# A change to a kernel

A Trainium2 kernel in raw Bass for eight cores. Each change is traced through the code before it is run; then its result is given, and at the end why.

## The inputs

From the reference program:

~~~python
kernel_name = 'mk_hybrid_d1_jaxref_r8_25d5ce'
~~~

The reference program's inputs, by name, type and shape, before any split over the cores:

~~~text
L0_attn_a_x: float32 [2, 1024, 128]
L0_attn_a_w_qkv: float32 [8, 16, 48]
L0_attn_a_w_proj: float32 [8, 16, 16]
L0_attn_a_b_proj: float32 [128]
L0_attn_b_ln1_g: float32 [128]
L0_attn_b_ln1_b: float32 [128]
L0_attn_b_w_qkv: float32 [128, 384]
L0_attn_b_b_qkv: float32 [384]
L0_attn_b_w_out: float32 [128, 128]
L0_attn_b_b_out: float32 [128]
L0_attn_b_ln2_g: float32 [128]
L0_attn_b_ln2_b: float32 [128]
L0_attn_b_w1: float32 [128, 512]
L0_attn_b_b1: float32 [512]
L0_attn_b_w2: float32 [512, 128]
L0_attn_b_b2: float32 [128]
L0_ffn_router_w: float32 [8, 128]
L0_ffn_w1: float32 [8, 512, 128]
L0_ffn_b1: float32 [8, 512]
L0_ffn_w2: float32 [8, 128, 512]
L0_ffn_b2: float32 [8, 128]
~~~

## The kernel

This version passes the check below. Parts that the changes do not touch are left out, as marked.

~~~python
from contextlib import ExitStack
import numpy as np
import concourse.bass as bass
from concourse import mybir
F32 = mybir.dt.float32
F32R = mybir.dt.float32r
BF16 = mybir.dt.bfloat16
ALU = mybir.AluOpType
ACT = mybir.ActivationFunctionType
AX = mybir.AxisListType.X
P = 128
B, N, CORES = 2, 1024, 8
OWN = B * N // CORES
BK = 64
TQ = OWN + BK
NT = N // P
H, D = 16, 8
SCALE = float(D) ** -0.5
EPS = 1e-5
PAIRS, QUADS = H // 2, H // 4
E, FF = 8, 512
LATE_EXPERTS = 2
FC = FF // P
WINDOWS = OWN // BK
K_PARTS = (0, 0, 0, 1, 1, 2)
Q_PARTS = (0, 1, 2, 0, 1, 0)
NR = len(K_PARTS)
PAIR_ROWS = 2 * D
STACK = NR * PAIR_ROWS
MAX_PARTS = 2
MAXROWS = slice(STACK, STACK + MAX_PARTS)
OWN_AT = BK
COLS0 = ((0, OWN_AT, P), (1, OWN_AT + P, P), (2, 0, BK))
# ... lines 34 to 40 stand in the diff
LN1G, LN1B, LN2G, LN2B, BQ, BKC, B1C = 0, 1, 2, 3, 4, 5, 6
STEPS = NT
ON_CHIP = 4
THROUGH_DRAM = ((ON_CHIP, PAIRS),)
STACKS_IN = 16 * 6
MAX_AT = ((1, 4, 7, 11, 14), (2, 4, 8, 12, 14))
TURN_AT = (12, 11)
VALUES_AT = ((0, 5, 8, 12), (3, 6, 10, 11))
NORM_AT = 15
AHEAD_OF = ((1, 3), (1, 4), (2, 0), (2, 1), (2, 2))
FIRST_PAIR = {2: [("max", 1, 2)], 3: [("v", 0)], 4: [("max", 1, 3)], 6: [("max", 1, 4)], 8: [("v", 1)],
# ... lines 52 to 74 left out
AHEAD = [("max", 0, 0), ("max", 0, 1), ("all_k", 1), ("all_q",), ("less_k", 1, 0), ("less_k", 1, 1), ("max", 0, 2),
         ("less_q", 1), ("less_k", 2, 0), ("less_k", 2, 1), ("max", 0, 3), ("less_q", 2), ("max", 0, 4),
         ("stack",), ("turn", 0), ("max", 1, 0), ("max", 1, 1)]
MAIN = AHEAD + [x for p in range(PAIRS) for i in range(2 * STEPS) for x in extras(p, i)]
SLOTTED = [x for x in MAIN if x[0] in ("max", "turn", "norm", "kstack", "qstack")]
# ... lines 80 to 83 left out
def offsets(sizes):
    at, found = 0, {}
    for name, n in sizes.items():
        found[name] = (at, at + n)
        at += n
    return found, at
def build(nc, dram, out):
    with ExitStack() as ctx:
        def sb(name, shape, dt=F32, stack=ctx):
            return stack.enter_context(nc.sbuf_tensor(name, shape, dt))
        sems = {}
        def S(name):
            if name not in sems:
                sems[name] = ctx.enter_context(nc.semaphore(name))
            return sems[name]
        def packed(name, sizes, dt):
            found, total = offsets(sizes)
            whole = sb(name, [P, total], dt)
            return whole, {k: whole[:, a:b] for k, (a, b) in found.items()}
        first, c1 = packed("first", FIRST, F32)
        later, c2 = packed("later", LATER, F32)
        halves, c3 = packed("halves", HALVES, BF16)
        second, c4 = packed("second", SECOND, F32)
        selects, c5 = packed("selects", SELECTS, BF16)
# ... lines 108 to 114 stand in the diff
        identb, less = c3["identb"], c3["less"]
        lessk, lessq = (c3[k].rearrange("p (s m) -> p s m", s=2) for k in ("lessk", "lessq"))
        selk, selq = (c3[k].rearrange("p (s m) -> p s m", s=3) for k in ("selk", "selq"))
        SELK, SELQ = ({1: first_sel} | {p: c5[f"{name}{p}"].rearrange("p (s m) -> p s m", s=3) for p in range(2, ON_CHIP)}
                      for name, first_sel in (("selk", selk), ("selq", selq)))
        causal = c3["causal"]
        tri = c3["tri"].rearrange("p (a b) -> p a b", a=E)
        b2 = sb("b2", [E, P])
        X = sb("X", [P, NT, P])
        XN = sb("XN", [P, NT, P])
        HN = sb("HN", [P, 3, P])
        rs = sb("rs", [P, 3, H])
# ... lines 127 to 133 left out
        hbk = sb("hbk", [P, 1])
        hbv = sb("hbv", [P, P])
        warmth = sb("warmth", [P, 512], BF16)
        XT = sb("XT", [P, N])
# ... lines 138 to 140 left out
        with ExitStack() as one:
            KA = sb("KA", [P, PAIRS, N], BF16, one)
            QZ = sb("QZ", [P, PAIRS, 2, TQ], BF16, one)
            QH = sb("QH", [P, PAIRS, 2, BK], BF16, one)
            Vs = sb("Vs", [P, NT, H, D + 1], F32, one)
# ... lines 146 to 156 left out
        with ExitStack() as two:
            XH = sb("XH", [P, TQ], F32R, two)
            XL = sb("XL", [P, TQ], F32R, two)
            CB = sb("CB", [P, E, TQ], F32, two)
            L = sb("L", [P, 3, E], F32, two)
            beats = sb("beats", [P, 3, E, E], BF16, two)
            ties = sb("ties", [P, 3, E, E], BF16, two)
            rank = sb("rank", [P, 3, E], F32, two)
            lmax = sb("lmax", [P, 3], F32, two)
            apart = sb("apart", [P, 3], F32, two)
            ratios = sb("ratios", [P, 3], F32, two)
            comb = sb("comb", [P, 3, E], F32, two)
            cres = sb("cres", [P, 3, E], F32, two)
            combT = sb("combT", [E, TQ], F32, two)
            yw = [sb(f"yw{j}", [P, TQ], F32, two) for j in range(2)]
            acc = sb("acc", [P, TQ], F32, two)
            with ExitStack() as hidden:
# ... lines 174 to 183 stand in the diff
            OTb = sb("OTb", [P, 2, QUADS, P], F32, two)
            Gb = sb("Gb", [P, FC, OWN], F32, two)
        ps = ctx.enter_context(nc.psum_tensor("ps", [P, 8, 512], F32))
        SB, OB, MB = (0, 1, 2), 3, (4, 6)
        LAST = (6, 5, 7)
        BACK = (0, 6, 3)
        UB, YB, CBB, TB = (0, 1, 2, 3), (4, 5, 6, 7), 6, 7
        REST = slice(ON_CHIP * PAIR_ROWS, P)
        kst = nc.dram_tensor("kst", (3, PAIR_ROWS, PAIRS - ON_CHIP, N), BF16, kind="Internal").ap()
        qst = nc.dram_tensor("qst", (3, PAIR_ROWS, PAIRS - ON_CHIP, 2 * TQ), BF16, kind="Internal").ap()
        block = ctx.enter_context(nc.Block())
        LATE_TURNS = 2 * WINDOWS - 2
        WITH_HALO, ALONE = ((0, P), (1, P), (2, BK)), ((0, P), (1, P))
        NORM_TILES = dict(na=tuple((t, P) for t in range(NT)), n0=WITH_HALO, nb=WITH_HALO,
# ... lines 198 to 209 left out
        def norm_apply(ve, tag, x, dst, i, rstd_count):
            t, n = NORM_TILES[tag][i]
            ve.wait_ge(S("norm_rstd"), rstd_count)
            nc.vector.tensor_scalar(dst[0:n, t, :], x[0:n, t, :], mv[0:n, t, 0:1], rstd[0:n, t:t + 1],
                                    ALU.subtract, ALU.mult).then_inc(S(f"{tag}_normed"), 1)
        def of_x(t, n):
            return X[0:n, t, :]
        SUMS = dict(n0=(2, 4, 1), nb=(0, 1, 2), nb2=(0, 1), n1=(4, 5))
        def sums(tag):
            return lambda t, n: ps[0:n, SUMS[tag][t], 0:P]
        def put_residual(tag, src, t, n):
            nc.tensor.matmul(sums(tag)(t, n), ident[0:n, 0:n], src[0:n, t, :], start=True, stop=False, skip_group_check=True)
# ... lines 222 to 225 left out
        RSTD_AT = dict(na=0, n0=2, nb=3, nb2=5, n1=6)
# ... lines 227 to 237 left out
        def norm_guard(ve, lo, hi, moments, to, scale, eps):
            ve.wait_ge(S("norm_moments"), moments)
            nc.vector.tensor_scalar(to[:, lo:hi], mv[:, lo:hi, 1], scale, eps, ALU.mult, ALU.add).then_inc(S("norm_guarded"), 1)
# ... lines 241 to 243 left out
        def keep_warm(n, bank=5):
            for _ in range(n):
                nc.tensor.matmul(ps[:, bank, :], warmth[:, 0:P], warmth[:, :], start=True, stop=True)
        def turn(pe, src, cols, bank, normed):
            for i, (t, at, n) in enumerate(cols):
                pe.wait_ge(S(normed), i + 1)
                last = nc.tensor.transpose(ps[:, bank, at:at + n], src[0:n, t, :], ident[0:n, 0:n])
# ... lines 251 to 261 left out
        class Mixture:
            def __init__(self, m, number, cols, residual, normed, warm):
                self.m, self.r, self.cols, self.residual, self.normed, self.warm = m, number, cols, residual, normed, warm
                self.n = sum(n for _, _, n in cols)
# ... lines 266 to 270 left out
            def tensor(self, pe):
                n, e0 = self.n, self.e0
                def up(e):
                    for f in range(FC):
                        w = slice(f * P, (f + 1) * P)
                        if e:
                            pe.wait_ge(S("gelu_out"), FC * (e0 + e - 1) + f + 1)
# ... lines 278 to 283 left out
                        if (e, f) == COMBINE_AT:
                            pe.wait_ge(self.sem("weights"), 1)
                            for t, at, k in self.cols:
                                last = nc.tensor.transpose(ps[0:E, TB, at:at + k], comb[0:k, t, :], ident[0:k, 0:k])
                            last.then_inc(self.sem("combT_full"), 1)
                def down(e):
# ... lines 290 to 294 left out
                    def product(f, a, g, k):
                        return nc.tensor.matmul(y, a[:, e, 1, f * P:(f + 1) * P], g[e % 2][:, f, 0:n],
                                                start=(f == 0 and k == 0), stop=(f == FC - 1 and k == 2))
# ... lines 298 to 316 left out
                pe.wait_ge(S(self.residual), len(self.cols))
                for t, at, k in self.cols:
                    last = nc.tensor.transpose(ps[:, YB[0], at:at + k], X[0:k, t, :], ident[0:k, 0:k])
                last.then_inc(S("residual_turned"), 1)
                keep_warm(*self.warm)
                for i, (t, at, k) in enumerate(self.cols):
                    pe.wait_ge(S(self.normed), i + 1)
                    for bank in (CBB, TB):
                        last = nc.tensor.transpose(ps[:, bank, at:at + k], XN[0:k, t, :], ident[0:k, 0:k])
# ... lines 326 to 328 left out
                for t, at, k in self.cols:
                    last = nc.tensor.matmul(ps[0:k, CBB, t * E:(t + 1) * E], XT[:, at:at + k], rw, start=True, stop=True)
# ... lines 331 to 342 left out
                pe.wait_ge(S("gelu_out"), FC * (e0 + E))
                pe.wait_ge(self.sem("acc"), E - 1)
                for t, at, k in self.cols:
                    nc.tensor.matmul(sums("nb")(t, k), acc[:, at:at + k], ident, start=True, stop=False, skip_group_check=True)
                pe.wait_ge(S("y_weighed"), e0 + E)
                for t, at, k in self.cols:
                    nc.tensor.matmul(sums("nb")(t, k), yw[(E - 1) % 2][:, at:at + k], ident, start=False, stop=True,
                                     skip_group_check=True).then_inc(self.sem("y_turned"), 1)
            def scalar(self, act):
# ... lines 352 to 356 left out
                def gelu(e, f):
                    act.wait_ge(S("up_done"), FC * (e0 + e) + f + 1)
                    if e >= 2 and f == 0:
                        act.wait_ge(S("g_low"), 2 * (e0 + e) - 2)
                    nc.scalar.activation(G[e % 2][:, f, 0:n], ps[:, UB[f], 0:n], ACT.Gelu,
                                         bias=b1e[:, e, f:f + 1]).then_inc(S("gelu_out"), 1)
                def high(e, half):
                    f = 2 * half
                    act.wait_ge(S("gelu_out"), FC * (e0 + e) + f + 2)
# ... lines 366 to 369 left out
                for e in range(E):
                    for f in range(FC):
# ... lines 372 to 378 left out
            def vector(self, ve):
                n, e0 = self.n, self.e0
                ve.wait_ge(self.sem("turned"), 1)
                nc.vector.tensor_copy(XT[:, 0:n], ps[:, CBB, 0:n]).then_inc(self.sem("xt"), 1)
                ve.wait_ge(self.sem("xt"), 1)
                ve.wait_ge(self.sem("xh"), 1)
                nc.vector.tensor_tensor(XL[:, 0:n], XT[:, 0:n], XH[:, 0:n], ALU.subtract).then_inc(self.sem("xl"), 1)
                def high(e):
                    if e >= 2:
                        ve.wait_ge(S("down_done"), e0 + e - 1)
                    ve.wait_ge(S("gelu_out"), FC * (e0 + e) + 2)
                    nc.vector.tensor_copy(GH[e % 2][:, 0:2, 0:n], G[e % 2][:, 0:2, 0:n]).then_inc(S("g_high_first"), 1)
                def low(e, half):
                    f = slice(2 * half, 2 * half + 2)
# ... lines 393 to 402 left out
                def weigh(e):
# ... lines 404 to 407 left out
                    nc.vector.tensor_tensor(yw[e % 2][:, 0:n], ps[:, YB[e % len(YB)], 0:n], CB[:, e, 0:n], ALU.mult)\
# ... lines 409 to 412 left out
                for e in range(2, E):
# ... lines 414 to 418 left out
                    if e == 2:
                        ve.wait_ge(self.sem("bias_full"), 1)
                        ve.wait_ge(self.sem("xh"), 1)
                        nc.vector.tensor_tensor(acc[:, 0:n], acc[:, 0:n], ps[:, CBB, 0:n], ALU.add).then_inc(self.sem("acc0"), 1)
# ... lines 423 to 427 left out
            def route(self, ve, first_half, second_half):
# ... lines 429 to 434 left out
                nt = len(self.cols)
                ve.wait_ge(S("l_clear"), 1)
                ve.wait_ge(self.sem("logits"), 1)
                for t, _, k in self.cols:
# ... lines 439 to 441 left out
                mine = l.unsqueeze(3).broadcast_to([P, nt, E, E])
                theirs = l.unsqueeze(2).broadcast_to([P, nt, E, E])
                ve.wait_ge(done, filled)
                tied = step(nc.vector.tensor_tensor(tie, theirs, mine, ALU.is_equal))
                highest = step(nc.vector.tensor_reduce(lmax[:, 0:nt], l, AX, ALU.max))
                beaten = step(nc.vector.tensor_tensor(beat, theirs, mine, ALU.is_gt))
                ve.wait_ge(done, tied)
                lower = step(nc.vector.tensor_tensor(tie, tie, tri.unsqueeze(1).broadcast_to([P, nt, E, E]), ALU.mult))
                ve.wait_ge(done, highest)
                step(nc.vector.tensor_tensor(cres[:, 0:nt, :], l,
                                             lmax[:, 0:nt].unsqueeze(2).broadcast_to([P, nt, E]), ALU.subtract))
                ve.wait_ge(done, lower)
                beaten = step(nc.vector.tensor_tensor(beat, beat, tie, ALU.add))
                first_half[0]()
                ve.wait_ge(done, beaten)
                ranked = step(nc.vector.tensor_reduce(rank[:, 0:nt, :], beat, AX, ALU.add))
# ... lines 458 to 460 left out
                chosen = step(nc.vector.scalar_tensor_tensor(c, r, 1.0, cres[:, 0:nt, :], ALU.is_equal, ALU.mult))
                ve.wait_ge(done, chosen)
                apart_at = step(nc.vector.tensor_reduce(apart[:, 0:nt], c, AX, ALU.add))
# ... lines 464 to 467 left out
                total = step(nc.vector.tensor_scalar(lmax[:, 0:nt], ratio, 1.0, None, ALU.add))
                second = step(nc.vector.scalar_tensor_tensor(c, r, 1.0, ratio.unsqueeze(2).broadcast_to([P, nt, E]),
                                                             ALU.is_equal, ALU.mult))
# ... lines 471 to 473 left out
                both = step(nc.vector.scalar_tensor_tensor(c, r, 0.0, c, ALU.is_equal, ALU.add))
                ve.wait_ge(done, inverse)
                ve.wait_ge(done, both)
                nc.vector.tensor_tensor(c, c, lmax[:, 0:nt].unsqueeze(2).broadcast_to([P, nt, E]), ALU.mult)\
                  .then_inc(self.sem("weights"), 1)
            def sync(self, sp):
# ... lines 480 to 483 left out
                sp.dma_start(CB[:, :, 0:self.n], combs.unsqueeze(0).broadcast_to([P, E, self.n])).then_inc(self.sem("cb_in"), 16)
            def gpsimd(self, g):
                n, nt = self.n, len(self.cols)
# ... lines 487 to 490 left out
                for e in range(E - 1):
# ... lines 492 to 494 left out
                    nc.gpsimd.tensor_tensor(acc[:, 0:n], acc[:, 0:n], yw[e % 2][:, 0:n], ALU.add).then_inc(self.sem("acc"), 1)
# ... lines 496 to 498 left out
        def _(sp):
# ... lines 500 to 516 left out
            for a, b in THROUGH_DRAM:
                row = 0
                for part, groups in ((0, 3), (1, 2), (2, 1)):
                    rows = PAIR_ROWS * groups
                    sp.dma_start(KA[row:row + rows, a:b, :].rearrange("r a t -> r (a t)"),
                                 kst[part, :, a - ON_CHIP:b - ON_CHIP, :].rearrange("q a t -> q (a t)").unsqueeze(0)
                                 .broadcast_to([groups, PAIR_ROWS, (b - a) * N])).then_inc(S(f"stacks_in{a}"), 16)
# ... lines 524 to 545 left out
        def _(g):
            nc.gpsimd.memset(mhalf[:, :], -0.5).then_inc(S("consts_set"), 1)
            nc.gpsimd.memset(euler[:, :], float(np.e)).then_inc(S("consts_set"), 1)
# ... lines 549 to 551 left out
            nc.gpsimd.memset(Vs[:, :, :, D:D + 1], 1.0).then_inc(S("vs_set"), 1)
            def split_weights(e):
                g.wait_ge(S(f"w_in{e % 2}"), 16 * (e // 2 + 1))
                for i in range(4):
                    c = (slice(None), i // 2, slice(256 * (i % 2), 256 * (i % 2) + 256))
# ... lines 557 to 561 left out
            g.wait_ge(S("vs_set"), 1)
            nc.gpsimd.tensor_tensor(hbk[:, :], colb[:, BKC:BKC + 1], hm[:, 0:1], ALU.mult).then_inc(S("hbk_set"), 1)
            nc.gpsimd.tensor_scalar(hbv[:, :], bvb, hm[:, 1:2], None, ALU.mult).then_inc(S("hbv_set"), 1)
            for t, n in ((0, P), (1, P), (2, BK)):
                nc.gpsimd.tensor_tensor(X[0:n, t, :], X[0:n, t, :], bpa[0:n, :], ALU.add).then_inc(S("x_biased"), 1)
            for e in range(E - LATE_EXPERTS):
                split_weights(e)
            norm_power(g, 0, 3, RSTD_AT["n0"] + 1, rstd)
            nc.gpsimd.memset(L[:, :, :], 0.0).then_inc(S("l_clear"), 1)
            mix0.gpsimd(g)
# ... lines 572 to 585 stand in the diff
                v = Vb[:, w0:w1, :, 0:D]
                nc.gpsimd.tensor_tensor(v, v, bias.rearrange("p (h d) -> p h d", h=H).unsqueeze(1)
                                        .broadcast_to([P, w1 - w0, H, D]), ALU.add).then_inc(S("vb_out"), 1)
            g.wait_ge(S("m0_x"), 2)
            g.wait_ge(S("norm_rstd"), RSTD_AT["nb"] + 2)
            for t, n in ALONE:
                nc.gpsimd.tensor_scalar(XN[0:n, t, :], X[0:n, t, :], mv[0:n, t, 0:1], rstd[0:n, t:t + 1],
                                        ALU.subtract, ALU.mult).then_inc(S("nb_normed"), 1)
            g.wait_ge(S("nb_normed"), 2)
            nc.gpsimd.tensor_tensor(XN[:, 0:2, :], XN[:, 0:2, :], bob.unsqueeze(1).broadcast_to([P, 2, P]),
                                    ALU.add).then_inc(S("xn_biased"), 1)
            norm_power(g, 0, 2, RSTD_AT["nb2"] + 1, rstd)
            g.wait_ge(S("nb2_normed"), 2)
            nc.gpsimd.tensor_tensor(XN[:, 0:2, :], XN[:, 0:2, :], b2b.unsqueeze(1).broadcast_to([P, 2, P]),
                                    ALU.add).then_inc(S("xn_biased"), 1)
            g.wait_ge(S("xn_biased"), 2)
            nc.gpsimd.tensor_tensor(X[:, 0:2, :], X[:, 0:2, :], XN[:, 0:2, :], ALU.add).then_inc(S("x_plus"), 1)
# ... lines 603 to 605 left out
        def _(act):
            act.wait_ge(S("first_in"), 16)
            nc.scalar.activation(wq0, wq0, ACT.Copy, scale=SCALE).then_inc(S("wq0_scaled"), 1)
            act.wait_ge(S("second_in"), 16)
            nc.scalar.activation(wq, wq, ACT.Copy, scale=SCALE).then_inc(S("wq_scaled"), 1)
            act.wait_ge(S("na_turned"), 1)
            nc.scalar.activation(XT[:, 0:512], ps[:, 0, :], ACT.Copy).then_inc(S("xt_first"), 1)
            for stage in range(3):
                for i in range(2):
                    c = slice(512 * i, 512 * i + 512)
# ... lines 616 to 640 left out
            def v_out(i):
                act.wait_ge(S("vs_set"), 1)
                act.wait_ge(S("a_v"), i + 1)
                nc.scalar.activation(Vs[:, 4 * i:4 * i + 4, :, 0:D].rearrange("p m h d -> p (m h) d"),
                                     ps[:, OB, :].rearrange("p (m d) -> p m d", d=D), ACT.Copy).then_inc(S("v_out"), 1)
            def turned(p):
# ... lines 647 to 650 left out
                nc.scalar.activation(QZ[MAXROWS, p, :, 0:BK],
# ... lines 652 to 679 left out
            for t, at, n in COLS0:
                act.wait_ge(S("pv_done"), STEPS * QUADS)
                nc.scalar.activation(OT[:, QUADS - 1, at:at + n], ps[:, OB, at:at + n], ACT.Copy).then_inc(S("o_out"), 1)
            for t, at, n in COLS0:
                act.wait_ge(S("o_back"), t + 1)
                nc.scalar.activation(XT[:, at:at + n], ps[:, BACK[t], 0:n], ACT.Copy).then_inc(S("o_xt"), 1)
            nc.scalar.activation(warm[:, :], mhalf[:, 0:1], ACT.Gelu)
            copy_sums(act, "n0", X, "x1")
            mix0.scalar(act)
            nc.scalar.activation(warm[:, :], mhalf[:, 0:1], ACT.Exp)
            copy_sums(act, "nb", X, "m0_x")
            act.wait_ge(S("b_turned"), 1)
            nc.scalar.activation(XT[:, 0:TQ], ps[:, TB, 0:TQ], ACT.Identity, bias=colb[:, LN1B:LN1B + 1],
# ... lines 693 to 704 stand in the diff
            def b_pt(u):
                act.wait_ge(S("b_pturned"), u + 1)
                if u >= 4:
                    act.wait_ge(S("b_pv"), u - 3)
                nc.scalar.activation(PT[u % 4][:, :, :], ps[:, 4 + u % 2, :].rearrange("p (a n) -> p a n", a=4),
                                     ACT.Copy).then_inc(S("b_pt"), 1)
            def b_xt(t):
                act.wait_ge(S("ob_back"), t + 1)
                nc.scalar.activation(XT[:, t * P:(t + 1) * P], ps[:, 2 + t, 0:P], ACT.Copy).then_inc(S("ob_xt"), 1)
            def b_out(u):
                act.wait_ge(S("b_pv"), u + 1)
                w, i = u // 2, u % 2
                at = BK * (w % 2)
                nc.scalar.activation(OTb[:, w // 2, 2 * i:2 * i + 2, at:at + BK],
                                     ps[:, 6 + i, 0:2 * BK].rearrange("p (q n) -> p q n", q=2),
# ... lines 720 to 723 left out
            for w0, w1, scale in ((0, 1, hm[:, 1:2]), (1, WINDOWS, 1.0)):
                nc.scalar.activation(Vb[:, w0:w1, :, 0:D].rearrange("p w h d -> p (w h) d"),
                                     ps[:, 6, w0 * P:w1 * P].rearrange("p (m d) -> p m d", d=D), ACT.Copy,
                                     scale=scale).then_inc(S("vb_scaled"), 1)
            b_exp(1)
            for u in range(2 * WINDOWS):
                if u < LATE_TURNS:
                    b_pt(u)
                if u + 2 < 2 * WINDOWS:
# ... lines 733 to 735 left out
            b_out(2 * WINDOWS - 1)
# ... lines 737 to 741 left out
            nc.scalar.activation(XT[:, 0:OWN], ps[:, TB, 0:OWN], ACT.Identity, bias=colb[:, LN2B:LN2B + 1],
                                 scale=colb[:, LN2G:LN2G + 1]).then_inc(S("b2_xt"), 1)
            for f in range(FC):
                act.wait_ge(S("mlp_up"), f + 1)
                nc.scalar.activation(Gb[:, f, :], ps[:, f, 0:OWN], ACT.Gelu, bias=colb[:, B1C + f:B1C + f + 1])\
# ... lines 747 to 753 left out
        def _(ve):
# ... lines 755 to 769 left out
            nc.vector.tensor_copy(XT[:, 512:1024], ps[:, 1, :]).then_inc(S("xt_second"), 1)
# ... lines 771 to 775 left out
            def gather_halo(a, b):
                nc.vector.tensor_copy(QH[0:STACK, a:b, :, :], QZ[0:STACK, a:b, :, 0:BK]).then_inc(S("qh_out"), 1)
# ... lines 778 to 789 left out
            def head_norm(q, bank):
                ve.wait_ge(S("o_turned"), q + 1)
                for t0, t1, n in ((0, 2, P), (2, 3, BK)):
                    o = ps[0:n, bank, t0 * P:t1 * P].rearrange("p (t h c) -> p t h c", t=t1 - t0, h=4)
                    r = rs[0:n, t0:t1, 4 * q:4 * q + 4]
                    nc.vector.reciprocal(r, o[:, :, :, D]).then_inc(S("rs_ready"), 1)
                for i, (t0, t1, n) in enumerate(((0, 2, P), (2, 3, BK))):
# ... lines 797 to 799 left out
                    nc.vector.tensor_tensor(
                        HN[0:n, t0:t1, 32 * q:32 * q + 32].rearrange("p t (h d) -> p t h d", h=4), o[:, :, :, 0:D],
                        r.unsqueeze(3).broadcast_to([n, t1 - t0, 4, D]), ALU.mult).then_inc(S("o_normed"), 1)
            seen = 0
            for item in SLOTTED:
                bank = MB[slot_of(item)]
                if item[0] == "max":
# ... lines 807 to 818 left out
                    nc.vector.tensor_reduce(mx[:, p % 2, c:c + 1], ps[:, bank:bank + 2, :].rearrange("p a n -> p (a n)"),
                                            AX, ALU.max, negate=True).then_inc(S("max_done"), 1)
# ... lines 821 to 833 left out
            for t, _, n in COLS0:
                ve.wait_ge(S("o_turned"), QUADS + t)
                nc.vector.reciprocal(rs[0:n, t, 4 * QUADS - 4:4 * QUADS],
                                     ps[0:n, LAST[t], 0:P].rearrange("p (h c) -> p h c", h=4)[:, :, D]).then_inc(S("rs_ready"), 1)
            for t, _, n in COLS0:
                ve.wait_ge(S("rs_ready"), 2 * QUADS - 1 + t)
                nc.vector.tensor_tensor(
                    HN[0:n, t, P - 32:P].rearrange("p (h d) -> p h d", h=4),
                    ps[0:n, LAST[t], 0:P].rearrange("p (h c) -> p h c", h=4)[:, :, 0:D],
                    rs[0:n, t, 4 * QUADS - 4:4 * QUADS].unsqueeze(2).broadcast_to([n, 4, D]), ALU.mult).then_inc(S("o_normed"), 1)
            norm_vector(ve, "n0", X, XN, "a_projected", "x1")
            mix0.vector(ve)
            for i in range(3):
                ve.wait_ge(S("m0_y_turned"), i + 1)
                norm_moments(ve, "nb", sums("nb"), i)
            for i in range(3):
                norm_aggregate(ve, "nb", i)
            norm_guard(ve, 0, 3, norm_at["nb"] + 3, rstd2, 1.0 + EPS, EPS * EPS)
            norm_guard(ve, 0, 3, norm_at["nb"] + 3, rstd, 1.0, EPS)
            ve.wait_ge(S("norm_rstd"), RSTD_AT["nb"] + 1)
            for t, n in WITH_HALO:
                ve.wait_ge(S("m0_x"), t + 1)
# ... lines 856 to 881 stand in the diff
                nc.vector.reciprocal(rs[:, t, :], o[:, :, D]).then_inc(S("b_inverse"), 1)
                ve.wait_ge(S("b_inverse"), t + 1)
                nc.vector.tensor_tensor(HN[:, t, :].rearrange("p (h d) -> p h d", h=H), o[:, :, 0:D],
                                        rs[:, t, :].unsqueeze(2).broadcast_to([P, H, D]), ALU.mult).then_inc(S("ob_normed"), 1)
            def b_pt(u):
                ve.wait_ge(S("b_pturned"), u + 1)
                ve.wait_ge(S("b_pv"), u - 3)
                nc.vector.tensor_copy(PT[u % 4][:, :, :], ps[:, 4 + u % 2, :].rearrange("p (a n) -> p a n", a=4))\
                  .then_inc(S("b_pt_late"), 1)
            for u in range(2 * WINDOWS):
                b_max(u)
                b_shift(u)
            for t, u in enumerate(range(LATE_TURNS, 2 * WINDOWS)):
# ... lines 895 to 900 left out
        def _(pe):
# ... lines 902 to 908 left out
            halo_and_rest = ps[:, 0:2, :].rearrange("p b n -> p (b n)")[:, 0:2 * TQ].rearrange("p (a n) -> p a n", a=2)[:, :, 0:BK]
            nc.tensor.transpose(halo_and_rest, XN[:, 2, :], ident)
            nc.tensor.transpose(ps[:, 0, TQ + BK:512], XN[:, 3, :], ident).then_inc(S("na_turned"), 1)
# ... lines 912 to 915 left out
            def first_of_k(i):
                pe.wait_ge(S(("xt_first", "xt_second")[i]), 1)
                nc.tensor.matmul(ps[0:STACK, 2 + i, :], wk0, XT[:, 512 * i:512 * i + 512], start=True, stop=True)\
                  .then_inc(S("k0_ready"), 1)
            def first_of_q(j):
                pe.wait_ge(S("wq0_scaled"), 1)
                nc.tensor.matmul(ps[0:STACK, 4 + j, 0:TQ], wq0[:, j, :], XT[:, 0:TQ], start=True, stop=True).then_inc(S("q0_ready"), 1)
            def less_k0(stage, i):
                pe.wait_ge(S("k0_copied"), 2 * (stage - 1) + i + 1)
                nc.tensor.matmul(ps[0:STACK, 2 + i, :], lessk[0:STACK, stage - 1, :],
                                 first_k[0:STACK, stage - 1, 512 * i:512 * i + 512],
                                 start=False, stop=True, skip_group_check=True).then_inc(S("k0_ready"), 1)
            def less_q0(stage, j):
                pe.wait_ge(S("q0_copied"), 2 * (stage - 1) + j + 1)
                nc.tensor.matmul(ps[0:STACK, 4 + j, 0:TQ], lessq[0:STACK, stage - 1, :], first_q[0:STACK, stage - 1, j, :],
                                 start=False, stop=True, skip_group_check=True).then_inc(S("q0_ready"), 1)
# ... lines 932 to 944 left out
            def do_all_k(i):
                nc.tensor.matmul(ps[:, i, :], wk, XT[:, 512 * i:512 * i + 512], start=True, stop=True).then_inc(S("k_ready"), 1)
            def do_all_q():
                pe.wait_ge(S("wq_scaled"), 1)
                pe.wait_ge(S("k0_copied"), 6)
                for j in range(2):
                    last = nc.tensor.matmul(ps[:, 2 + j, 0:TQ], wq[:, j * P:(j + 1) * P], XT[:, 0:TQ], start=True, stop=True)
                last.then_inc(S("q_ready"), 1)
            def do_less_k(stage, i):
                pe.wait_ge(S(f"k_copied{i}"), stage)
                nc.tensor.matmul(ps[:, i, :], less, partk[:, stage - 1, 512 * i:512 * i + 512],
                                 start=False, stop=True, skip_group_check=True).then_inc(S("k_ready"), 1)
            def do_less_q(stage):
                pe.wait_ge(S("q_copied"), stage)
                for j in range(2):
                    last = nc.tensor.matmul(ps[:, 2 + j, 0:TQ], less, partq[:, stage - 1, j, :],
                                            start=False, stop=True, skip_group_check=True)
# ... lines 962 to 975 left out
            def do_v(i):
                if i:
                    pe.wait_ge(S("v_out"), 1)
                for t in range(4):
                    m = 4 * i + t
                    last = nc.tensor.matmul(ps[:, OB, t * P:(t + 1) * P], XT[:, m * P:(m + 1) * P], wv, start=True, stop=True)
                last.then_inc(S("a_v"), 1)
            do_all_k(0)
            def slot_free(item):
                at = SLOTTED.index(item)
                if at < 2:
                    return
                before = SLOTTED[at - 2]
# ... lines 989 to 998 left out
            def do_max(p, c):
# ... lines 1000 to 1010 left out
                if c < 4:
                    at = OWN_AT + P * (c % 2)
                    q = QZ[0:STACK, p, c // 2, at:at + P]
# ... lines 1014 to 1020 left out
            def do_turn(p):
# ... lines 1022 to 1024 left out
                for c in range(5):
                    o = ps[MAXROWS, bank, c * P:(c + 1) * P] if c < 4 else ps[MAXROWS, bank + 1, 0:P]
                    last = nc.tensor.matmul(o, mparts[:, p % 2, c, :], identb, start=True, stop=True)
                last.then_inc(S("turned"), 1)
            def do_norm(q):
# ... lines 1030 to 1032 left out
                for t, at, n in COLS0:
                    last = nc.tensor.transpose(ps[0:n, bank, t * P:(t + 1) * P], OT[:, q, at:at + n], ident)
                last.then_inc(S("o_turned"), 1)
            def do_pv(q, k):
# ... lines 1037 to 1041 left out
                for h in range(4):
                    last = nc.tensor.matmul(ps[32 * h:32 * h + D + 1, OB, 0:TQ], Vs[:, k, 4 * q + h, :],
# ... lines 1044 to 1063 left out
            DO = dict(kstack=do_kstack, qstack=do_qstack, max=do_max, turn=do_turn, norm=do_norm, pv=do_pv, less_k=do_less_k, less_q=do_less_q,
                      stack=do_stack, v=do_v, all_k=do_all_k, all_q=do_all_q)
# ... lines 1066 to 1086 left out
            for i, (t, at, n) in enumerate(COLS0):
                pe.wait_ge(S("o_out"), QUADS + i)
                nc.tensor.transpose(ps[0:n, LAST[t], 0:P], OT[:, QUADS - 1, at:at + n], ident).then_inc(S("o_turned"), 1)
            put_residual("n0", X, *WITH_HALO[-1])
            for t, at, n in COLS0:
                pe.wait_ge(S("o_normed"), 2 * QUADS - 1 + t)
                nc.tensor.transpose(ps[:, BACK[t], 0:n], HN[0:n, t, :], ident[0:n, 0:n]).then_inc(S("o_back"), 1)
            keep_warm(1)
            pe.wait_ge(S("later_in"), 16)
            for t, at, n in COLS0:
                pe.wait_ge(S("o_xt"), t + 1)
                nc.tensor.matmul(sums("n0")(t, n), XT[:, at:at + n], wpa, start=False, stop=True, skip_group_check=True)\
                  .then_inc(S("a_projected"), 1)
            keep_warm(4)
            pe.wait_ge(S("small_in"), 16)
            mix0.tensor(pe)
            keep_warm(10, 3)
# ... lines 1104 to 1113 stand in the diff
                                            start=True, stop=True)
# ... lines 1115 to 1134 stand in the diff
                if u >= 2:
                    pe.wait_ge(S("b_pt"), u - 1)
                for a in range(4):
                    last = nc.tensor.transpose(ps[:, 4 + u % 2, a * P:(a + 1) * P], PB[u % 4][:, a, :], ident)
                last.then_inc(S("b_pturned"), 1)
            def b_values(u):
                w, i = u // 2, u % 2
                if u < LATE_TURNS:
                    pe.wait_ge(S("b_pt"), u + 1)
                else:
                    pe.wait_ge(S("b_pt_late"), u - LATE_TURNS + 1)
                if u == 0:
                    pe.wait_ge(S("vb_out"), 2)
# ... lines 1148 to 1159 stand in the diff
                    last = nc.tensor.transpose(ps[:, t, q * P:(q + 1) * P], OTb[:, t, q, :], ident)
# ... lines 1161 to 1166 stand in the diff
                put_residual("nb2", XN, t, P)
            def b_project(t):
# ... lines 1169 to 1182 stand in the diff
                    b_values(u - 1)
            b_back(0)
            b_values(2 * WINDOWS - 1)
            b_heads(1)
            b_project(0)
            b_back(1)
            b_project(1)
            keep_warm(9, 6)
            turn(pe, HN, COLS1, TB, "nb2_normed").then_inc(S("b2_turned"), 1)
            keep_warm(3, 6)
            pe.wait_ge(S("b2_xt"), 1)
            for f in range(FC):
                nc.tensor.matmul(ps[:, f, 0:OWN], w1b[:, f * P:(f + 1) * P], XT[:, 0:OWN], start=True, stop=True).then_inc(S("mlp_up"), 1)
# ... lines 1196 to 1198 left out
            for f in range(FC):
                pe.wait_ge(S("mlp_gelu"), f + 1)
                for t in range(2):
                    ins = nc.tensor.matmul(sums("n1")(t, P), Gb[:, f, t * P:(t + 1) * P], w2b[:, f, :],
                                           start=False, stop=(f == FC - 1), skip_group_check=True)
                    if f == FC - 1:
# ... lines 1205 to 1207 left out
def kernel(**inputs):
# ... lines 1209 to 1211 left out
    a = {k: np.ascontiguousarray(v) for k, v in inputs.items()}
    f32, bf16 = np.float32, ml_dtypes.bfloat16
    def blockdiag(w):
        g, ci, co = w.shape
        full = np.zeros((g * ci, g * co), f32)
# ... lines 1217 to 1219 left out
    def rows(v):
        return np.broadcast_to(v, (P, v.shape[0]))
    def selector(parts, pair=1):
        full = np.zeros((P, 3, STACK), f32)
        for r, part in enumerate(parts):
            for i in range(PAIR_ROWS):
                full[PAIR_ROWS * pair + i, part, PAIR_ROWS * r + i] = 1
        return full.reshape(P, -1)
    def taking_off(parts):
        full = np.zeros((P, 2, STACK), f32)
        for r, part in enumerate(parts):
            for i in range(PAIR_ROWS * r, PAIR_ROWS * (r + 1)):
                full[i, :part, i] = -1
        return full.reshape(P, -1)
    wqkv = blockdiag(a["L0_attn_a_w_qkv"])
# ... lines 1235 to 1243 stand in the diff
    bq = a["L0_attn_b_b_qkv"]
    cols = [a["L0_attn_b_ln1_g"], a["L0_attn_b_ln1_b"], a["L0_attn_b_ln2_g"], a["L0_attn_b_ln2_b"],
            bq[0:P], bq[P:2 * P]] + [a["L0_attn_b_b1"][f * P:(f + 1) * P] for f in range(FC)]
    cols += [np.zeros(P, f32)] * (12 - len(cols))
    def pack(sizes, parts, dt):
        for name, n in sizes.items():
            assert parts[name].shape == (P, n), (name, parts[name].shape)
        return np.ascontiguousarray(np.concatenate([parts[k] for k in sizes], axis=1).astype(dt) if dt is bf16
                                    else np.concatenate([parts[k] for k in sizes], axis=1))
# ... lines 1253 to 1259 stand in the diff
    shared = {
        "first": pack(FIRST, dict(ident=np.eye(P, dtype=f32), wk0=np.tile(wqkv[:, P:P + PAIR_ROWS], (1, NR)),
                                  wq0=np.tile(wq[:, :, 0].reshape(P, 2, PAIR_ROWS), (1, 1, NR)).reshape(P, 2 * STACK)), f32),
        "second": pack(SECOND, dict(wq=wq.reshape(P, 2 * P), wk=wqkv[:, P:2 * P], wv=wqkv[:, 2 * P:]), f32),
        "halves": pack(HALVES, dict(identb=np.eye(P, dtype=f32), less=-np.eye(P, dtype=f32),
                                    lessk=taking_off(K_PARTS), lessq=taking_off(Q_PARTS),
                                    selk=selector(K_PARTS), selq=selector(Q_PARTS),
                                    causal=causal, tri=rows(np.tril(np.ones((E, E), f32), -1).reshape(-1))), bf16),
        "selects": pack(SELECTS, {f"{name}{p}": selector(parts, p) for p in range(2, ON_CHIP)
                                  for name, parts in (("selk", K_PARTS), ("selq", Q_PARTS))}, bf16),
        "b2": a["L0_ffn_b2"],
        "ones": np.ones((MAX_PARTS, PAIRS * N), bf16),
        "ffn_w": np.ascontiguousarray(np.stack(
            [a["L0_ffn_w1"].transpose(0, 2, 1),
             a["L0_ffn_w2"].reshape(E, P, FC, P).transpose(0, 3, 2, 1).reshape(E, P, FF)], axis=2)),
# ... lines 1275 to 1277 left out
    for c in range(CORES):
        row, start = c // (CORES // B), OWN * (c % (CORES // B))
        order = np.roll(np.arange(N), BK - start)
        order = np.concatenate([order[BK:TQ], order[0:BK], order[TQ:]])
        hm = np.ones((P, 2), f32)
        if start == 0:
            hm[:, 0] = 0
            hm[0:BK, 1] = 0
        in_maps.append({f"in_{k}": v for k, v in shared.items()}
                       | {"in_x": np.ascontiguousarray(x[row, order]), "in_later": pack(LATER, later | {"hm": hm}, f32)})
# ... lines 1288 to 1290 left out
    out = nc.dram_tensor("out", (OWN, P), F32, kind="ExternalOutput").ap()
    build(nc, dram, out)
    r = run_bass_kernel_spmd(nc, in_maps, core_ids=list(range(CORES)))
    return np.concatenate([r.results[c]["out"] for c in range(CORES)]).reshape(B, N, P)
~~~

## The check

Each version is built for the chip and then run in the instruction-level simulator with its race detector on. The run must end, and the outputs must be finite and agree with the reference within bounds. A version can fail by a data race, a semaphore race, a deadlock, NaN or inf, wrong values, a read of memory that it has not written, or a refusal by the build. The simulator fills memory that was never written with NaN and refuses most reads of bytes that still belong to an earlier tile.

## Change 1, to the kernel above

~~~diff
--- before.py
+++ after.py
@@ -34,7 +34,7 @@
 COLS1 = ((0, 0, P), (1, P, P))
 FIRST = dict(ident=P, wk0=STACK, wq0=2 * STACK)
 SECOND = dict(wq=2 * P, wk=P, wv=P)
-LATER = dict(wpa=P, bpa=P, rw=E, b1e=E * FC, colb=12, maskh=H, hm=2,
+LATER = dict(wpa=P, bpa=P, rw=E, b1e=E * FC, colb=12, mask4=4, hm=2,
              wqkvb=3 * P, bvb=P, bob=P, b2b=P, wob=P, w1b=FF, w2b=FC * P)
 HALVES = dict(identb=P, less=P, lessk=2 * STACK, lessq=2 * STACK, selk=3 * STACK, selq=3 * STACK, causal=P, tri=E * E)
 SELECTS = dict(selk2=3 * STACK, selq2=3 * STACK, selk3=3 * STACK, selq3=3 * STACK)
@@ -108,7 +108,7 @@
         ident, wk0 = c1["ident"], c1["wk0"]
         wq0 = c1["wq0"].rearrange("p (j m) -> p j m", j=2)
         wq, wk, wv = (c4[k] for k in SECOND)
-        wpa, bpa, rw, colb, maskh, hm = (c2[k] for k in ("wpa", "bpa", "rw", "colb", "maskh", "hm"))
+        wpa, bpa, rw, colb, mask4, hm = (c2[k] for k in ("wpa", "bpa", "rw", "colb", "mask4", "hm"))
         wqkvb, bvb, bob, b2b, wob, w1b = (c2[k] for k in ("wqkvb", "bvb", "bob", "b2b", "wob", "w1b"))
         w2b = c2["w2b"].rearrange("p (f c) -> p f c", c=P)
         b1e = c2["b1e"].rearrange("p (e f) -> p e f", f=FC)
@@ -174,10 +174,9 @@
                 G = [sb(f"G{j}", [P, FC, TQ], F32, hidden) for j in range(2)]
                 GH = [sb(f"GH{j}", [P, FC, TQ], F32R, hidden) for j in range(2)]
                 GL = [sb(f"GL{j}", [P, FC, TQ], F32R, hidden) for j in range(2)]
-            QF = sb("QF", [P, OWN], F32, two)
-            QM = sb("QM", [P, WINDOWS, H, BK], F32, two)
+            QM = sb("QM", [P, WINDOWS, 4, BK], F32, two)
             KT = sb("KT", [P, TQ], F32, two)
-            Vb = sb("Vb", [P, WINDOWS, H, 32], F32, two)
+            Vb = sb("Vb", [P, WINDOWS, H, D + 1], F32, two)
             PB = [sb(f"PB{j}", [P, 4, P], F32, two) for j in range(4)]
             PT = [sb(f"PT{j}", [P, 4, P], F32, two) for j in range(4)]
             mxb = sb("mxb", [P, 4, PAIRS // 2], F32, two)
@@ -572,14 +571,7 @@
             norm_power(g, 0, 3, RSTD_AT["nb"] + 1, rstd2)
             norm_power(g, 0, 3, RSTD_AT["nb"] + 2, rstd)
             g.wait_ge(S("later_in"), 16)
-            nc.gpsimd.memset(Vb[:, :, :, :], 0.0).then_inc(S("vb_zero"), 1)
-            g.wait_ge(S("vb_zero"), 1)
             nc.gpsimd.memset(Vb[:, :, :, D:D + 1], 1.0).then_inc(S("vb_set"), 1)
-            g.wait_ge(S("bq_out"), 1)
-            for w, h in ((1, slice(8, H)), (2, slice(0, H)), (3, slice(0, H))):
-                nh = h.stop - h.start
-                nc.gpsimd.tensor_tensor(QM[:, w, h, :], QF[:, w * BK:(w + 1) * BK].unsqueeze(1).broadcast_to([P, nh, BK]),
-                                        maskh[:, h].unsqueeze(2).broadcast_to([P, nh, BK]), ALU.mult).then_inc(S("qm_late"), 1)
             g.wait_ge(S("hbv_set"), 1)
             g.wait_ge(S("vb_scaled"), 2)
             for w0, w1, bias in ((0, 1, hbv), (1, WINDOWS, bvb)):
@@ -693,12 +685,8 @@
                                  scale=colb[:, LN1G:LN1G + 1]).then_inc(S("b_xt"), 1)
             act.wait_ge(S("b_k"), 1)
             act.wait_ge(S("hbk_set"), 1)
-            nc.scalar.activation(KT[:, 0:BK], ps[:, 1, 0:BK], ACT.Identity, bias=hbk[:, 0:1], scale=hm[:, 0:1]).then_inc(S("bk_out"), 1)
-            nc.scalar.activation(KT[:, BK:P], ps[:, 1, BK:P], ACT.Identity, bias=colb[:, BKC:BKC + 1]).then_inc(S("bk_out"), 1)
-            act.wait_ge(S("b_k"), 2)
-            nc.scalar.activation(KT[:, P:TQ], ps[:, 4, P:TQ], ACT.Identity, bias=colb[:, BKC:BKC + 1]).then_inc(S("bk_out"), 1)
-            act.wait_ge(S("b_q"), 2)
-            nc.scalar.activation(QF[:, :], ps[:, 5, 0:OWN], ACT.Identity, bias=colb[:, BQ:BQ + 1]).then_inc(S("bq_out"), 1)
+            nc.scalar.activation(KT[:, 0:BK], ps[:, 4, 0:BK], ACT.Identity, bias=hbk[:, 0:1], scale=hm[:, 0:1]).then_inc(S("bk_out"), 1)
+            nc.scalar.activation(KT[:, BK:TQ], ps[:, 4, BK:TQ], ACT.Identity, bias=colb[:, BKC:BKC + 1]).then_inc(S("bk_out"), 1)
             def b_exp(u):
                 act.wait_ge(S("b_shifted"), u + 1)
                 nc.scalar.activation(PB[u % 4][:, :, :], PB[u % 4][:, :, :], ACT.Exp).then_inc(S("b_exp"), 1)
@@ -856,26 +844,27 @@
                 nc.vector.tensor_scalar(HN[0:n, t, :], X[0:n, t, :], mv[0:n, t, 0:1], rstd2[0:n, t:t + 1],
                                         ALU.subtract, ALU.mult).then_inc(S("nb1_normed"), 1)
             ve.wait_ge(S("b_q"), 1)
-            def spread(w, i):
-                h = slice(8 * i, 8 * i + 8)
-                q = ps[:, 3, w * BK:(w + 1) * BK].unsqueeze(1).broadcast_to([P, 8, BK])
-                nc.vector.scalar_tensor_tensor(QM[:, w, h, :], q, colb[:, BQ:BQ + 1], maskh[:, h].unsqueeze(2).broadcast_to([P, 8, BK]),
-                                               ALU.add, ALU.mult).then_inc(S("qm_early"), 1)
+            def spread(w):
+                q = ps[:, 5, w * BK:(w + 1) * BK].unsqueeze(1).broadcast_to([P, 4, BK])
+                nc.vector.scalar_tensor_tensor(QM[:, w, :, :], q, colb[:, BQ:BQ + 1], mask4.unsqueeze(2).broadcast_to([P, 4, BK]),
+                                               ALU.add, ALU.mult).then_inc(S("qm_out"), 1)
             def scores_of(u):
-                return ps[:, u % 4, :].rearrange("p (a n) -> p a n", n=P)
+                x = 2 * (u % 2)
+                return ps[:, x:x + 2, 0:2 * P].rearrange("p b (k n) -> p b k n", k=2)
+            def by_pairs(tile):
+                return tile.rearrange("p (b k) n -> p b k n", b=2)
             def b_max(u):
                 ve.wait_ge(S("b_scored"), u + 1)
-                nc.vector.tensor_reduce(mxb[:, u % 4, :], scores_of(u), AX, ALU.max).then_inc(S("b_max"), 1)
+                nc.vector.tensor_reduce(mxb[:, u % 4, :].rearrange("p (b k) -> p b k", b=2), scores_of(u), AX, ALU.max).then_inc(S("b_max"), 1)
             def b_shift(u):
                 ve.wait_ge(S("b_max"), u + 1)
                 if u >= 4:
                     ve.wait_ge(S("b_pturned"), u - 3)
-                nc.vector.tensor_tensor(PB[u % 4][:, :, :], scores_of(u),
-                                        mxb[:, u % 4, :].unsqueeze(2).broadcast_to([P, 4, P]),
+                nc.vector.tensor_tensor(by_pairs(PB[u % 4][:, :, :]), scores_of(u),
+                                        mxb[:, u % 4, :].rearrange("p (b k) -> p b k", b=2).unsqueeze(3).broadcast_to([P, 2, 2, P]),
                                         ALU.subtract).then_inc(S("b_shifted"), 1)
-            spread(0, 0)
-            spread(0, 1)
-            spread(1, 0)
+            for w in range(WINDOWS):
+                spread(w)
             def b_norm(t):
                 ve.wait_ge(S("ob_turned"), t + 1)
                 o = ps[:, t, :].rearrange("p (h c) -> p h c", h=H)
@@ -1104,10 +1093,8 @@
             turn(pe, HN, COLS0, TB, "nb1_normed").then_inc(S("b_turned"), 1)
             keep_warm(3, 3)
             pe.wait_ge(S("b_xt"), 1)
-            nc.tensor.matmul(ps[:, 1, 0:P], wqkvb[:, P:2 * P], XT[:, 0:P], start=True, stop=True).then_inc(S("b_k"), 1)
-            nc.tensor.matmul(ps[:, 3, 0:OWN], wqkvb[:, 0:P], XT[:, BK:TQ], start=True, stop=True).then_inc(S("b_q"), 1)
-            nc.tensor.matmul(ps[:, 4, P:TQ], wqkvb[:, P:2 * P], XT[:, P:TQ], start=True, stop=True).then_inc(S("b_k"), 1)
             nc.tensor.matmul(ps[:, 5, 0:OWN], wqkvb[:, 0:P], XT[:, BK:TQ], start=True, stop=True).then_inc(S("b_q"), 1)
+            nc.tensor.matmul(ps[:, 4, 0:TQ], wqkvb[:, P:2 * P], XT[:, 0:TQ], start=True, stop=True).then_inc(S("b_k"), 1)
             def b_all_values():
                 for w in range(WINDOWS):
                     last = nc.tensor.matmul(ps[:, 6, w * P:(w + 1) * P], XT[:, w * BK:w * BK + P], wqkvb[:, 2 * P:3 * P],
@@ -1115,20 +1102,20 @@
                 last.then_inc(S("b_v"), 1)
             def b_scores(u):
                 w, i = u // 2, u % 2
-                if u % 2 == 0 and w < 2:
-                    pe.wait_ge(S("bk_out"), 2 + w)
-                if u < 3:
-                    pe.wait_ge(S("qm_early"), u + 1)
-                else:
-                    pe.wait_ge(S("qm_late"), w)
-                if u >= 4:
-                    pe.wait_ge(S("b_shifted"), u - 3)
-                nc.tensor.matmul(ps[:, u % 4, :].rearrange("p (a n) -> p a n", a=4)[:, :, BK:P], identb,
-                                 causal[:, BK:P].unsqueeze(1).broadcast_to([P, 4, BK]), start=True, stop=False, skip_group_check=True)
+                x = 2 * (u % 2)
+                if u >= 2:
+                    pe.wait_ge(S("b_shifted"), u - 1)
+                for b in range(2):
+                    nc.tensor.matmul(ps[:, x + b, 0:2 * P].rearrange("p (k n) -> p k n", k=2)[:, :, BK:P], identb,
+                                     causal[:, BK:P].unsqueeze(1).broadcast_to([P, 2, BK]), start=True, stop=False, skip_group_check=True)
+                if u == 0:
+                    pe.wait_ge(S("bk_out"), 2)
+                pe.wait_ge(S("qm_out"), w + 1)
                 for a in range(4):
-                    h = 2 * (4 * i + a)
-                    last = nc.tensor.matmul(ps[:, u % 4, a * P:(a + 1) * P], QM[:, w, h:h + 2, :].rearrange("p j n -> p (j n)"),
-                                            KT[:, w * BK:w * BK + P], start=False, stop=(a == 3), skip_group_check=True)
+                    b, k = a % 2, a // 2
+                    r = slice(64 * i + 32 * b, 64 * i + 32 * b + 32)
+                    last = nc.tensor.matmul(ps[:, x + b, k * P:(k + 1) * P], QM[r, w, 2 * k:2 * k + 2, :].rearrange("p j n -> p (j n)"),
+                                            KT[r, w * BK:w * BK + P], start=False, stop=(a >= 2), skip_group_check=True)
                 last.then_inc(S("b_scored"), 1)
             def b_turn(u):
                 pe.wait_ge(S("b_exp"), u + 1)
@@ -1148,12 +1135,12 @@
                 if u >= 2:
                     pe.wait_ge(S("ob_out"), u - 1)
                 for g in range(8):
-                    last = nc.tensor.matmul(ps[32 * (g % 4):32 * (g % 4) + 32, 6 + i, (g // 4) * BK:(g // 4 + 1) * BK],
+                    last = nc.tensor.matmul(ps[32 * (g % 4):32 * (g % 4) + D + 1, 6 + i, (g // 4) * BK:(g // 4 + 1) * BK],
                                             Vb[:, w, 8 * i + g, :], PT[u % 4][:, g // 2, (g % 2) * BK:(g % 2 + 1) * BK],
                                             start=True, stop=True, skip_group_check=True)
                 last.then_inc(S("b_pv"), 1)
             def b_heads(t):
-                pe.wait_ge(S("b_shifted"), 5 + t)
+                pe.wait_ge(S("b_shifted"), 2 * WINDOWS - 1)
                 for q in range(QUADS):
                     if q % 2 == 0:
                         pe.wait_ge(S("ob_out"), 4 * t + 3 + q // 2)
@@ -1161,6 +1148,7 @@
                 last.then_inc(S("ob_turned"), 1)
             def b_back(t):
                 pe.wait_ge(S("ob_normed"), t + 1)
+                pe.wait_ge(S("b_shifted"), 2 * WINDOWS)
                 nc.tensor.transpose(ps[:, 2 + t, 0:P], HN[:, t, :], ident).then_inc(S("ob_back"), 1)
                 if t == 0:
                     pe.wait_ge(S("xn_biased"), 1)
@@ -1169,14 +1157,14 @@
                 pe.wait_ge(S("ob_xt"), t + 1)
                 nc.tensor.matmul(sums("nb2")(t, P), XT[:, t * P:(t + 1) * P], wob, start=False, stop=True, skip_group_check=True)\
                   .then_inc(S("b_projected"), 1)
-            for u in range(4):
+            for u in range(2):
                 b_scores(u)
                 if u == 1:
                     b_all_values()
             for u in range(2 * WINDOWS):
                 b_turn(u)
-                if u + 4 < 2 * WINDOWS:
-                    b_scores(u + 4)
+                if u + 2 < 2 * WINDOWS:
+                    b_scores(u + 2)
                 if u == LATE_TURNS:
                     b_heads(0)
                 if u:
@@ -1235,9 +1223,10 @@
     wq = np.zeros((P, 2, H // 2, 2, D), f32)
     for j in range(2):
         wq[:, j, :, j] = wqkv[:, 0:P].reshape(P, H // 2, 2, D)[:, :, j]
-    maskh = np.zeros((P, H), f32)
-    for h in range(H):
-        maskh[h * D:(h + 1) * D, h] = SCALE
+    mask4 = np.zeros((P, 4), f32)
+    for s in range(4):
+        for g in range(4):
+            mask4[32 * g + s * D:32 * g + (s + 1) * D, s] = SCALE
     causal = np.zeros((P, P), f32)
     for i in range(P):
         causal[i, BK + i % BK + 1:] = -1e30
@@ -1253,7 +1242,7 @@
     later = dict(wpa=blockdiag(a["L0_attn_a_w_proj"]), bpa=rows(a["L0_attn_a_b_proj"]),
                  rw=a["L0_ffn_router_w"].T,
                  b1e=a["L0_ffn_b1"].reshape(E, FC, P).transpose(2, 0, 1).reshape(P, E * FC),
-                 colb=np.stack(cols, axis=1), maskh=maskh, wqkvb=a["L0_attn_b_w_qkv"],
+                 colb=np.stack(cols, axis=1), mask4=mask4, wqkvb=a["L0_attn_b_w_qkv"],
                  bvb=rows(bq[2 * P:3 * P]), bob=rows(a["L0_attn_b_b_out"]), b2b=rows(a["L0_attn_b_b2"]),
                  wob=a["L0_attn_b_w_out"], w1b=a["L0_attn_b_w1"],
                  w2b=a["L0_attn_b_w2"].reshape(FC, P, P).transpose(1, 0, 2).reshape(P, FC * P))
~~~

### Trace

1. Hunks in order.
- `LATER` and the unpack: `maskh` (16 columns) becomes `mask4` (4).
- Allocation: `QF` goes; `QM` is [P,4,4,64]; `Vb` is [P,4,16,9].
- Pool queue: the zero memset, `vb_zero`, the `bq_out` wait and the three `qm_late` multiplies go.
- ACT: `KT` comes from bank 4 in two pieces; `QF` and `bq_out` go.
- DVE: `spread(w)` reads bank 5 and raises `qm_out`; scores span two banks, 256 columns each.
- PE: one q matmul (bank 5), one k matmul (bank 4); `b_scores` uses 32-row operands in banks 2(u%2)+b; `b_values` writes 9 partitions per head; `b_heads` and `b_back` get new `b_shifted` waits; look-ahead goes from 4 to 2.
- Host: `mask4` is built and packed.

2. Does the head arithmetic survive? `mask4[32 * g + s * D:..., s] = SCALE` makes `QM[32g:32g+32, w, s]` hold only head 4g+s. In `b_scores`, `r` starts at 64i+32b, so g=2i+b, and `QM[r, w, 2k:2k+2]` gives heads 8i+4b+2k and the next. For u=1, a=3: i=1, b=1, k=1, rows 96 to 127, heads 14 and 15, bank 3, columns 128 to 255. `by_pairs` puts (b,k) at PB index 2b+k=3, and `b_values` takes g=6,7 from `PT[...][:, g // 2]`, which is index 3 and heads 14 and 15. For u=0, a=1: b=1, k=0, heads 4 and 5, PB index 2, g=4,5. The indices agree.

3. Operand shapes: stationary [32,128], moving [32,128], output [128,128]. The Trainium skill's TensorE page allows operand starts at partitions 0/32/64/96, so rows 96 to 127 are a legal row tile. q and k outputs are 256 and 320 columns, inside one bank. `scores_of` is [P,2,2,128], three free dims; the reduce gives [P,2,2], matching the rearranged `mxb`; `b_shift` has only one PSUM tensor. `spread` has one PSUM input, a pointer scalar and one SBUF input, all starting at partition 0.

4. Do different row tiles meet in one bank? Row tile 64i+32b always goes to bank 2i+b, since x=2(u%2)=2i. Within one u, neighbouring matmuls alternate banks x and x+1. The PSUM page's error concerns different row tiles of one tiling mode in one bank. The only other writer here is the causal matmul, which uses all 128 rows and precedes the products; matmuls start and complete in program order. No pair of 32-row tiles shares a bank.

5. Accumulation. The causal matmul with `start=True` clears the bank over all four quadrants and writes columns 64–127 and 192–255. Each product with `start=False` overwrites columns 0–63 (or 128–191) and adds on the masked half. Each bank gets one clear per u, before both products. Mask and scores add as intended.

6. Are bank 0–3 readers finished before overwriting? For u=0 and 1, banks 0–2 were the `nb` sums; DVE read them for moments, ACT in `copy_sums`. `HN` is normalized after `m0_x` t+1, and PE's `turn` waits `nb1_normed`, so both readers are done. Bank 3 held warm-up output. For u=2, `b_shifted >= 1` means shift(0) has read banks 0,1; u=7 waits 6, so shift(5) has read 2,3.

7. Banks 4 and 5. `b_turn(0)` writes bank 4 after ACT's `KT` reads: `b_scores(0)` waits `bk_out` 2. `b_turn(1)` writes bank 5, which `spread(0..3)` reads, yet PE has by then only waited `qm_out` 2. Can spread(3) still be reading? `b_turn(1)` waits `b_exp` 2, which needs `b_shifted` 2, raised by a DVE instruction queued behind all four spreads. VectorE is a strict FIFO, and the DVE page says the next op does not start until the pipe empties unless unheld ops overlap. Between spread(3) and shift(1) also stand max(0), the `b_max` wait, shift(0) and max(1), and the scores of u=1. The spread reads are over; the order is indirect but real.

8. Who fills the narrower `Vb`? Columns 0:8 come from the two ACT copies covering all windows, column 8 from `memset(Vb[:, :, :, D:D + 1], 1.0)`. All nine are written. The bias add waits `vb_scaled` 2, and PE waits `vb_out` 2 behind the memset on the Pool queue; each core starts its share of a later instruction only after finishing its earlier share. ACT's own waits there are left out.

9. Partitions 9–31 of each quadrant in banks 6 and 7 are no longer written by `b_values`, but `b_out` copies all 128 partitions of columns 0–127. Is this NaN? Bank 6 columns 0–127 were fully written by `b_all_values`, w=0. Bank 7 was fully written by `turn(pe, HN, COLS0, TB, ...)` over 320 columns. Both are finite. The transpose moves them to columns c=9..31 of each head; `b_norm` reads only `0:D` and `D`. The values do not leak.

10. Addresses. `QM`, `KT`, `Vb`, `PB` shift within the released `hidden` space: QM 0–4096, KT to 5376, Vb to 7680, PB to 15872, over G0, G1, GH0. The Pool memset now falls on G1. It follows `norm_power` for `nb`; the moments follow `m0_y_turned`, hence every down product, which had needed every split of G. norm_power's own wait is in a left-out line. Space shrinks.

11. Removed waits. `b_q` 2, `b_k` 2, `bq_out`, `qm_late`, `qm_early`, `vb_zero` and `bk_out` 3 have no remaining printed waiter.

12. Deadlock. PE: scores 0,1, values, then turn(u), scores(u+2), values(u-1). At u=0, turn waits exp(0), from shift(0), from scores(0). scores(2) needs shift(0) and `qm_out` 2, raised first on DVE. In the middle, shift(4) waits `b_pturned` 1, already given. At u=5, scores(7) needs shift(5), which turn(5) implied. At u=6, heads(0) waits `b_shifted` 7: scores(6) went out at u=4 and shift(6) needs `b_pturned` 3. Its `ob_out` 4 needs values(3), issued at u=4. b_back(0) waits `b_shifted` 8; scores(7) was issued and shift(7) precedes `b_norm(0)` on DVE. No cycle.

13. Tail banks. heads(0) and heads(1) write banks 0 and 1, last read by shift(6), covered by 7. shift(7) reads 2 and 3 meanwhile. `b_back` writes 2+t after 8. `put_residual` into bank t follows `ob_normed` t+1, whose multiply is the last read.

14. Weighing. No fault was followed to the end. The riskiest access is PE's `b_turn(1)` write of bank 5 against spread(2) and spread(3), closed by `b_exp` standing behind `b_shifted` on the in-order DVE queue; next is the stale part of banks 6 and 7, closed by the full-width earlier writes. The forecast is that the version passes.

Verdict before the run: it passes the check (chance of passing: 85 in 100).

### Result

The version passed the check. It also gave the right result on a Trainium2 chip.

## Why change 1 passed

A near version failed with a data race:

~~~text
PsumBankConflict: PSUM bank conflict (core 0): DVE READ(ps) and the earlier PE WRITE(ps) both use PSUM bank 0, partitions 0-31, and nothing orders them: the earlier instruction is PE instruction #748 and engine DVE is only synchronized with PE instructions through #735.
Prior Instruction I-2764 :  PE Matmult out=[dt.float32@ps_set+320:[[4096, 128], [1, 64]]] in=[dt.bfloat16@halves_set+1280:[[1408, 128], [1, 64]], dt.bfloat16@halves_set:[[1408, 128], [1, 128]]] start_tensor_calc=True stop_tensor_calc=False tile_size=(128, 128) tile_position=(0, 0) 
[cut]
~~~

From that version to this one (the hunks that bear on the fault; 4 others are left out):

~~~diff
--- before.py
+++ after.py
@@ -850,14 +850,17 @@
                                                ALU.add, ALU.mult).then_inc(S("qm_out"), 1)
             def scores_of(u):
-                return ps[:, 0:4, (u % 4) * P:(u % 4 + 1) * P]
+                x = 2 * (u % 2)
+                return ps[:, x:x + 2, 0:2 * P].rearrange("p b (k n) -> p b k n", k=2)
+            def by_pairs(tile):
+                return tile.rearrange("p (b k) n -> p b k n", b=2)
             def b_max(u):
                 ve.wait_ge(S("b_scored"), u + 1)
-                nc.vector.tensor_reduce(mxb[:, u % 4, :], scores_of(u), AX, ALU.max).then_inc(S("b_max"), 1)
+                nc.vector.tensor_reduce(mxb[:, u % 4, :].rearrange("p (b k) -> p b k", b=2), scores_of(u), AX, ALU.max).then_inc(S("b_max"), 1)
             def b_shift(u):
                 ve.wait_ge(S("b_max"), u + 1)
                 if u >= 4:
                     ve.wait_ge(S("b_pturned"), u - 3)
-                nc.vector.tensor_tensor(PB[u % 4][:, :, :], scores_of(u),
-                                        mxb[:, u % 4, :].unsqueeze(2).broadcast_to([P, 4, P]),
+                nc.vector.tensor_tensor(by_pairs(PB[u % 4][:, :, :]), scores_of(u),
+                                        mxb[:, u % 4, :].rearrange("p (b k) -> p b k", b=2).unsqueeze(3).broadcast_to([P, 2, 2, P]),
                                         ALU.subtract).then_inc(S("b_shifted"), 1)
             for w in range(WINDOWS):
@@ -1100,16 +1103,18 @@
             def b_scores(u):
                 w, i = u // 2, u % 2
-                at = (u % 4) * P
-                if u >= 4:
-                    pe.wait_ge(S("b_shifted"), u - 3)
-                for a in range(4):
-                    nc.tensor.matmul(ps[:, a, at + BK:at + P], identb, causal[:, BK:P], start=True, stop=False, skip_group_check=True)
+                x = 2 * (u % 2)
+                if u >= 2:
+                    pe.wait_ge(S("b_shifted"), u - 1)
+                for b in range(2):
+                    nc.tensor.matmul(ps[:, x + b, 0:2 * P].rearrange("p (k n) -> p k n", k=2)[:, :, BK:P], identb,
+                                     causal[:, BK:P].unsqueeze(1).broadcast_to([P, 2, BK]), start=True, stop=False, skip_group_check=True)
                 if u == 0:
                     pe.wait_ge(S("bk_out"), 2)
                 pe.wait_ge(S("qm_out"), w + 1)
                 for a in range(4):
-                    r = slice(32 * a, 32 * a + 32)
-                    last = nc.tensor.matmul(ps[:, a, at:at + P], QM[r, w, 2 * i:2 * i + 2, :].rearrange("p j n -> p (j n)"),
-                                            KT[r, w * BK:w * BK + P], start=False, stop=True, skip_group_check=True)
+                    b, k = a % 2, a // 2
+                    r = slice(64 * i + 32 * b, 64 * i + 32 * b + 32)
+                    last = nc.tensor.matmul(ps[:, x + b, k * P:(k + 1) * P], QM[r, w, 2 * k:2 * k + 2, :].rearrange("p j n -> p (j n)"),
+                                            KT[r, w * BK:w * BK + P], start=False, stop=(a >= 2), skip_group_check=True)
                 last.then_inc(S("b_scored"), 1)
             def b_turn(u):
@@ -1153,5 +1158,5 @@
                 nc.tensor.matmul(sums("nb2")(t, P), XT[:, t * P:(t + 1) * P], wob, start=False, stop=True, skip_group_check=True)\
                   .then_inc(S("b_projected"), 1)
-            for u in range(4):
+            for u in range(2):
                 b_scores(u)
                 if u == 1:
@@ -1159,6 +1164,6 @@
             for u in range(2 * WINDOWS):
                 b_turn(u)
-                if u + 4 < 2 * WINDOWS:
-                    b_scores(u + 4)
+                if u + 2 < 2 * WINDOWS:
+                    b_scores(u + 2)
                 if u == LATE_TURNS:
                     b_heads(0)
~~~

The likeliest break was a score matmul writing a bank that DVE still reads. The near version gave each unit a column range in all four banks and issued four units ahead, waiting on `b_shifted` only from `u >= 4`.

The message names a PE write at offset 320 of bank 0. That fits `at + BK` with at = 256, so the first causal matmul of u=2 or u=6. DVE was synchronized through #735. If #735 is the last product of u=0, then 8 matmuls of u=1 and 4 of `b_all_values` make #748 the first of u=2. The reader is then likely `b_max(0)` or `b_shift(0)`; the message does not name it.

The columns are disjoint, but the PSUM skill page makes a collision a matter of bank and quadrant, not address.

Here `x = 2 * (u % 2)` gives neighbouring units banks 0–1 and 2–3. `pe.wait_ge(S("b_shifted"), u - 1)` makes unit u wait for shift(u-2), the last reader of its pair. Look-ahead falls to two. The kernel before the change was protected by one bank per unit, `ps[:, u % 4, :]`, with reuse only after `b_shifted` u-3.

The trace in hindsight. Step 6 decided it: u=2 waits for shift(0), u=7 for shift(5). Steps 12 and 13 carry that through to the tail banks.

Step 10 is false in "over G0, G1, GH0". Each of these buffers is 4·320·4 = 5120 bytes, so GH0 ends at 15360 and `PB`, ending at 15872, also covers 512 bytes of GH1 (assuming unpadded, in-order allocation).

Step 14 ranks `b_turn(1)` riskiest; its closing line is sound, but the near run failed at the score banks.

Steps 6, 8 and 10 partly rest on left-out lines: `copy_sums`, ACT's waits before the `Vb` copies, and `norm_power`'s wait. The pass settles those for the simulator; the chip run gave the right result.

To carry over. When score units are regrouped over PSUM banks, list for each unit in flight the banks PE writes and DVE reads, and check that the wait before each write covers the last reader of that bank; disjoint columns do not separate two engines.
